# Moving the hand-over of kernel-slice splitting between the Vector and Pool engines in a fused embedding, pair-interaction and MLP tower

A Trainium2 kernel in raw Bass, reviewed for correctness before it was run.

## The reference

~~~python
import numpy as np
import jax
import jax.numpy as jnp
def _softmax(x, axis=-1):
    return jax.nn.softmax(x, axis=axis)
def _gelu(x):
    return jax.nn.gelu(x, approximate=True)
def _silu(x):
    return jax.nn.silu(x)
def _sigmoid(x):
    return jax.nn.sigmoid(x)
def _layernorm(x, axis=-1, eps=1e-05):
    m = jnp.mean(x, axis=axis, keepdims=True)
    v = jnp.var(x, axis=axis, keepdims=True)
    return (x - m) / jnp.sqrt(v + eps)
def _scatter_add(tgt, idx, src, axis=0):
    return tgt.at[idx].add(src)
def _segment_sum(src, seg, n):
    return jax.ops.segment_sum(src, seg, n)
kernel_name = 'mk_dlrm_tower_d1_rec_r8_5889e6'
def setup_inputs(seed: int=0):
    np.random.seed(seed)
    _w = jnp.asarray
    def _rec_inputs():
        import jax
        import jax.numpy as jnp
        _tk = jax.random.key(seed)
        dense_ctx = jax.random.normal(jax.random.fold_in(_tk, 190), (512, 16), jnp.float32)
        ids = jnp.stack([jax.random.randint(jax.random.fold_in(_tk, 200 + f), (512,), 0, v, jnp.int32) for f, v in enumerate([1250, 1250, 12500, 1250, 12500, 1250, 12500, 1250, 1000, 12500, 125000, 1250, 1250, 12500, 12500, 125000, 1250, 1000, 1250, 125000, 1250, 1000, 1250, 12500, 1250, 1250, 1250, 1250, 1250, 1250, 1250, 1250])], axis=1)
        tbl_0 = 0.05 * jax.random.normal(jax.random.fold_in(_tk, 500 + 0), (1250, 64), jnp.float32)
        tbl_1 = 0.05 * jax.random.normal(jax.random.fold_in(_tk, 500 + 1), (1250, 64), jnp.float32)
        tbl_2 = 0.05 * jax.random.normal(jax.random.fold_in(_tk, 500 + 2), (12500, 64), jnp.float32)
        tbl_3 = 0.05 * jax.random.normal(jax.random.fold_in(_tk, 500 + 3), (1250, 64), jnp.float32)
        tbl_4 = 0.05 * jax.random.normal(jax.random.fold_in(_tk, 500 + 4), (12500, 64), jnp.float32)
        tbl_5 = 0.05 * jax.random.normal(jax.random.fold_in(_tk, 500 + 5), (1250, 64), jnp.float32)
        tbl_6 = 0.05 * jax.random.normal(jax.random.fold_in(_tk, 500 + 6), (12500, 64), jnp.float32)
        tbl_7 = 0.05 * jax.random.normal(jax.random.fold_in(_tk, 500 + 7), (1250, 64), jnp.float32)
        tbl_8 = 0.05 * jax.random.normal(jax.random.fold_in(_tk, 500 + 8), (1000, 64), jnp.float32)
        tbl_9 = 0.05 * jax.random.normal(jax.random.fold_in(_tk, 500 + 9), (12500, 64), jnp.float32)
        tbl_10 = 0.05 * jax.random.normal(jax.random.fold_in(_tk, 500 + 10), (125000, 64), jnp.float32)
        tbl_11 = 0.05 * jax.random.normal(jax.random.fold_in(_tk, 500 + 11), (1250, 64), jnp.float32)
        tbl_12 = 0.05 * jax.random.normal(jax.random.fold_in(_tk, 500 + 12), (1250, 64), jnp.float32)
        tbl_13 = 0.05 * jax.random.normal(jax.random.fold_in(_tk, 500 + 13), (12500, 64), jnp.float32)
        tbl_14 = 0.05 * jax.random.normal(jax.random.fold_in(_tk, 500 + 14), (12500, 64), jnp.float32)
        tbl_15 = 0.05 * jax.random.normal(jax.random.fold_in(_tk, 500 + 15), (125000, 64), jnp.float32)
        tbl_16 = 0.05 * jax.random.normal(jax.random.fold_in(_tk, 500 + 16), (1250, 64), jnp.float32)
        tbl_17 = 0.05 * jax.random.normal(jax.random.fold_in(_tk, 500 + 17), (1000, 64), jnp.float32)
        tbl_18 = 0.05 * jax.random.normal(jax.random.fold_in(_tk, 500 + 18), (1250, 64), jnp.float32)
        tbl_19 = 0.05 * jax.random.normal(jax.random.fold_in(_tk, 500 + 19), (125000, 64), jnp.float32)
        tbl_20 = 0.05 * jax.random.normal(jax.random.fold_in(_tk, 500 + 20), (1250, 64), jnp.float32)
        tbl_21 = 0.05 * jax.random.normal(jax.random.fold_in(_tk, 500 + 21), (1000, 64), jnp.float32)
        tbl_22 = 0.05 * jax.random.normal(jax.random.fold_in(_tk, 500 + 22), (1250, 64), jnp.float32)
        tbl_23 = 0.05 * jax.random.normal(jax.random.fold_in(_tk, 500 + 23), (12500, 64), jnp.float32)
        tbl_24 = 0.05 * jax.random.normal(jax.random.fold_in(_tk, 500 + 24), (1250, 64), jnp.float32)
        tbl_25 = 0.05 * jax.random.normal(jax.random.fold_in(_tk, 500 + 25), (1250, 64), jnp.float32)
        tbl_26 = 0.05 * jax.random.normal(jax.random.fold_in(_tk, 500 + 26), (1250, 64), jnp.float32)
        tbl_27 = 0.05 * jax.random.normal(jax.random.fold_in(_tk, 500 + 27), (1250, 64), jnp.float32)
        tbl_28 = 0.05 * jax.random.normal(jax.random.fold_in(_tk, 500 + 28), (1250, 64), jnp.float32)
        tbl_29 = 0.05 * jax.random.normal(jax.random.fold_in(_tk, 500 + 29), (1250, 64), jnp.float32)
        tbl_30 = 0.05 * jax.random.normal(jax.random.fold_in(_tk, 500 + 30), (1250, 64), jnp.float32)
        tbl_31 = 0.05 * jax.random.normal(jax.random.fold_in(_tk, 500 + 31), (1250, 64), jnp.float32)
        _rk = jax.random.fold_in(_tk, 7)
        W_top1 = 0.0606339 * jax.random.normal(jax.random.fold_in(_tk, 801), (272, 512), jnp.float32)
        W_top2 = 0.0441942 * jax.random.normal(jax.random.fold_in(_tk, 802), (512, 256), jnp.float32)
        W_top3 = 0.0625 * jax.random.normal(jax.random.fold_in(_tk, 803), (256, 1), jnp.float32)
        b_top1 = jnp.zeros((512,), jnp.float32)
        b_top2 = jnp.zeros((256,), jnp.float32)
        return (dense_ctx, ids, tbl_0, tbl_1, tbl_2, tbl_3, tbl_4, tbl_5, tbl_6, tbl_7, tbl_8, tbl_9, tbl_10, tbl_11, tbl_12, tbl_13, tbl_14, tbl_15, tbl_16, tbl_17, tbl_18, tbl_19, tbl_20, tbl_21, tbl_22, tbl_23, tbl_24, tbl_25, tbl_26, tbl_27, tbl_28, tbl_29, tbl_30, tbl_31, W_top1, b_top1, W_top2, b_top2, W_top3)
    dense_ctx, ids, tbl_0, tbl_1, tbl_2, tbl_3, tbl_4, tbl_5, tbl_6, tbl_7, tbl_8, tbl_9, tbl_10, tbl_11, tbl_12, tbl_13, tbl_14, tbl_15, tbl_16, tbl_17, tbl_18, tbl_19, tbl_20, tbl_21, tbl_22, tbl_23, tbl_24, tbl_25, tbl_26, tbl_27, tbl_28, tbl_29, tbl_30, tbl_31, W_top1, b_top1, W_top2, b_top2, W_top3 = _rec_inputs()
    def _L0_rec_setup():
        import jax, jax.numpy as jnp
        import numpy as np
        EMB_DIM = 64
        NUM_FIELDS = 32
        NUM_PAIRS = NUM_FIELDS * (NUM_FIELDS - 1) // 2
        D1 = 256
        BATCH = 256
        key = jax.random.key(seed)
        k1, k2, k3 = jax.random.split(key, 3)
        feat_emb = jax.random.normal(k1, (BATCH, NUM_FIELDS, EMB_DIM), dtype=jnp.float32)
        lim_k = float(np.sqrt(6.0 / (EMB_DIM + EMB_DIM)))
        kernel = jax.random.uniform(k2, (EMB_DIM, NUM_PAIRS, EMB_DIM), minval=-lim_k, maxval=lim_k, dtype=jnp.float32)
        lim_w = float(np.sqrt(6.0 / (NUM_PAIRS + D1)))
        W = jax.random.uniform(k3, (D1, NUM_PAIRS), minval=-lim_w, maxval=lim_w, dtype=jnp.float32)
        b = jnp.zeros((D1,), dtype=jnp.float32)
        return {'feat_emb': feat_emb, 'kernel': kernel, 'W': W, 'b': b}
    _L0_rec_all = _L0_rec_setup()
    _L0_rec_in = {k: v for k, v in _L0_rec_all.items() if k in ('kernel', 'W', 'b')}
    del _L0_rec_all
    return {'dense_ctx': dense_ctx, 'ids': ids, 'tbl_0': tbl_0, 'tbl_1': tbl_1, 'tbl_2': tbl_2, 'tbl_3': tbl_3, 'tbl_4': tbl_4, 'tbl_5': tbl_5, 'tbl_6': tbl_6, 'tbl_7': tbl_7, 'tbl_8': tbl_8, 'tbl_9': tbl_9, 'tbl_10': tbl_10, 'tbl_11': tbl_11, 'tbl_12': tbl_12, 'tbl_13': tbl_13, 'tbl_14': tbl_14, 'tbl_15': tbl_15, 'tbl_16': tbl_16, 'tbl_17': tbl_17, 'tbl_18': tbl_18, 'tbl_19': tbl_19, 'tbl_20': tbl_20, 'tbl_21': tbl_21, 'tbl_22': tbl_22, 'tbl_23': tbl_23, 'tbl_24': tbl_24, 'tbl_25': tbl_25, 'tbl_26': tbl_26, 'tbl_27': tbl_27, 'tbl_28': tbl_28, 'tbl_29': tbl_29, 'tbl_30': tbl_30, 'tbl_31': tbl_31, 'W_top1': W_top1, 'b_top1': b_top1, 'W_top2': W_top2, 'b_top2': b_top2, 'W_top3': W_top3, 'L0_rec_kernel': _L0_rec_in['kernel'], 'L0_rec_W': _L0_rec_in['W'], 'L0_rec_b': _L0_rec_in['b']}
def reference(dense_ctx, ids, tbl_0, tbl_1, tbl_2, tbl_3, tbl_4, tbl_5, tbl_6, tbl_7, tbl_8, tbl_9, tbl_10, tbl_11, tbl_12, tbl_13, tbl_14, tbl_15, tbl_16, tbl_17, tbl_18, tbl_19, tbl_20, tbl_21, tbl_22, tbl_23, tbl_24, tbl_25, tbl_26, tbl_27, tbl_28, tbl_29, tbl_30, tbl_31, W_top1, b_top1, W_top2, b_top2, W_top3, L0_rec_kernel, L0_rec_W, L0_rec_b):
    import jax
    import jax.numpy as jnp
    def _L0_rec_ref(feat_emb, kernel, W, b):
        import jax, jax.numpy as jnp
        import numpy as np
        EMB_DIM = 64
        NUM_FIELDS = 32
        NUM_PAIRS = NUM_FIELDS * (NUM_FIELDS - 1) // 2
        D1 = 256
        BATCH = 256
        num_fields = feat_emb.shape[1]
        rows, cols = np.triu_indices(num_fields, k=1)
        p = feat_emb[:, rows, :]
        q = feat_emb[:, cols, :]
        pij = jnp.einsum('bpe,dpe,bpd->bp', p, kernel, q)
        return pij @ W.T + b
    e = jnp.stack([tbl_0[ids[:, 0]], tbl_1[ids[:, 1]], tbl_2[ids[:, 2]], tbl_3[ids[:, 3]], tbl_4[ids[:, 4]], tbl_5[ids[:, 5]], tbl_6[ids[:, 6]], tbl_7[ids[:, 7]], tbl_8[ids[:, 8]], tbl_9[ids[:, 9]], tbl_10[ids[:, 10]], tbl_11[ids[:, 11]], tbl_12[ids[:, 12]], tbl_13[ids[:, 13]], tbl_14[ids[:, 14]], tbl_15[ids[:, 15]], tbl_16[ids[:, 16]], tbl_17[ids[:, 17]], tbl_18[ids[:, 18]], tbl_19[ids[:, 19]], tbl_20[ids[:, 20]], tbl_21[ids[:, 21]], tbl_22[ids[:, 22]], tbl_23[ids[:, 23]], tbl_24[ids[:, 24]], tbl_25[ids[:, 25]], tbl_26[ids[:, 26]], tbl_27[ids[:, 27]], tbl_28[ids[:, 28]], tbl_29[ids[:, 29]], tbl_30[ids[:, 30]], tbl_31[ids[:, 31]]], axis=1)
    z = _L0_rec_ref(e, L0_rec_kernel, L0_rec_W, L0_rec_b)
    z = z.reshape(z.shape[0], -1)
    h = jnp.concatenate([z, dense_ctx], axis=1)
    h = jnp.maximum(h @ W_top1 + b_top1, 0.0)
    h = jnp.maximum(h @ W_top2 + b_top2, 0.0)
    y = h @ W_top3
    return y
_drawn_inputs = setup_inputs
def setup_inputs(seed=0):
    import zlib
    import numpy as np
    out = dict(_drawn_inputs(seed))
    spreads = {'b_top1': (0.0, 0.1), 'b_top2': (0.0, 0.1), 'L0_rec_b': (0.0, 0.1)}
    factors = {'tbl_0': 3.544,
     'tbl_1': 3.084,
     'tbl_2': 3.098,
     'tbl_3': 3.146,
     'tbl_4': 3.324,
     'tbl_5': 3.166,
     'tbl_6': 3.274,
     'tbl_7': 3.158,
     'tbl_8': 3.543,
     'tbl_9': 3.114,
     'tbl_10': 3.307,
     'tbl_11': 3.13,
     'tbl_12': 3.101,
     'tbl_13': 3.432,
     'tbl_14': 3.234,
     'tbl_15': 3.398,
     'tbl_16': 3.589,
     'tbl_17': 3.242,
     'tbl_18': 3.342,
     'tbl_19': 3.062,
     'tbl_20': 3.251,
     'tbl_21': 3.523,
     'tbl_22': 3.643,
     'tbl_23': 2.97,
     'tbl_24': 3.563,
     'tbl_25': 3.021,
     'tbl_26': 3.108,
     'tbl_27': 3.375,
     'tbl_28': 3.229,
     'tbl_29': 3.384,
     'tbl_30': 3.373,
     'tbl_31': 3.405}
    for name, (base, spread) in spreads.items():
        noise = np.random.default_rng([zlib.crc32(name.encode()), seed]).standard_normal(out[name].shape)
        drawn = base * np.exp(spread * noise) if base else spread * noise
        out[name] = jnp.asarray(drawn.astype(out[name].dtype))
    for name, factor in factors.items():
        out[name] = (out[name] * factor).astype(out[name].dtype)
    return out
~~~

## The kernel before

This version passed the check below.

~~~python
from contextlib import ExitStack
import concourse.bass as bass
from concourse import mybir
F32 = mybir.dt.float32
F32R = mybir.dt.float32r
U32 = mybir.dt.uint32
I32 = mybir.dt.int32
ALU = mybir.AluOpType
ACT = mybir.ActivationFunctionType
P = 128
BATCH = 512
FIELDS = 32
EMB = 64
D1 = 256
CTX = 16
H1, H2 = 512, 256
BT = BATCH // P
CHUNKS = FIELDS // 2
CHUNK_ORDER = list(range(CHUNKS))
FIELD = [2 * k + f for k in CHUNK_ORDER for f in range(2)]
ONE_HOT = (0, )
FIELDS_FIRST = [0, 1]
V_ROWS = 125
SPLITS_FIRST = 1
OH_RING = 4
TILES = [(c, i) for c in range(CHUNKS) for i in range(2 * c + 1)]
NT = len(TILES)
GROUPS = NT // 2
COLS = 4
SLOTS = 16
WIN = COLS * SLOTS
WINS = NT // WIN
KS = 8
SLICES = NT // KS
K_RAW = 3
K_RING = 8
POOL_FROM = 10
EARLY = 3
VECTOR_LEAD = 24
POOL_LEAD = 40
T_RING = 3
LEAD = 4
E_RING = 3
G_RING = 4
LATE = SLICES - 8
CTX_ROWS = 96
PROD_RING = 4
def pair_index(i, j):
    return i * FIELDS - i * (i + 1) // 2 + (j - i - 1)
GATHERED = [c for c in range(CHUNKS) if c not in ONE_HOT]
FIELDS_ORDER = FIELDS_FIRST + [c for c in range(CHUNKS) if c not in FIELDS_FIRST]
def last_group(c):
    return ((c + 1) ** 2 - 1) // 2
def plan():
    steps, slices, chunks = [], 0, 0
    for g in range(GROUPS):
        room = (2 * g - KS) // KS + K_RING
        while chunks < CHUNKS and (chunks < len(FIELDS_FIRST) or
                                   chunks * chunks - min(LEAD, max(0, 2 * chunks - 2)) <= 2 * g + 1):
            early = EARLY * (chunks - 1) // 2 if chunks >= len(FIELDS_FIRST) else SPLITS_FIRST if chunks else 0
            while slices < min(POOL_FROM, room, early):
                steps.append(("split", slices))
                slices += 1
            c = FIELDS_ORDER[chunks]
            steps.append(("one_hot" if c in ONE_HOT else "fields", c))
            chunks += 1
        while slices < SLICES and KS * slices <= 2 * g + 1 + KS:
            steps.append(("split", slices))
            slices += 1
        steps.append(("group", g))
        lead = VECTOR_LEAD if slices < POOL_FROM else POOL_LEAD
        if g % 4 == 3 and slices < min(SLICES, room, (2 * g + lead) // KS):
            steps.append(("split", slices))
            slices += 1
    return steps
def build(nc, ids, ids_t, iota, pick, tables, kern, w_pairs, b_int, ctx_rows, w_ctx_rows, w1, b1, w2, b2, w3, ident, selector, out):
    steps = plan()
    with ExitStack() as ctx:
        def sb(name, shape, dt=F32):
            return ctx.enter_context(nc.sbuf_tensor(name, shape, dt))
        def sem(name):
            return ctx.enter_context(nc.semaphore(name))
        ids_sb = sb("ids_sb", [P, BT, FIELDS], U32)
        gathered = sb("gathered", [P, G_RING, BT, 2 * EMB])
        table_raw = sb("table_raw", [V_ROWS, 2, 10 * EMB])
        table_split = sb("table_split", [V_ROWS, 2, 10, 2 * EMB], F32R)
        one_hot = sb("one_hot", [V_ROWS, OH_RING, BATCH], F32R)
        iota_sb = sb("iota_sb", list(iota.shape))
        pick_sb = sb("pick_sb", [P, 3 * EMB], F32R)
        x_split = sb("x_split", [P, FIELDS, BATCH], F32R)
        partner = sb("partner", [P, E_RING, BATCH])
        k_raw = sb("k_raw", [P, K_RAW, KS * P])
        k_hi = sb("k_hi", [P, K_RING, KS, P], F32R)
        k_lo = sb("k_lo", [P, K_RING, KS, P], F32R)
        prod = sb("prod", [P, PROD_RING, 2, BATCH])
        pair_sums = sb("pair_sums", [P, WINS, BATCH])
        ids_raw, ids_f = pair_sums[0:V_ROWS, 0:2].bitcast(I32), pair_sums[0:V_ROWS, 2:4]
        ident_sb = sb("ident_sb", [P, P])
        sel_sb = sb("sel_sb", [P, 2 * 32 - 2])
        w_pairs_raw = k_raw[:, 0, :].rearrange("p (w n) -> p w n", n=D1)
        ctx_split = sb("ctx_split", [CTX_ROWS, BATCH], F32R)
        w_ctx_split = sb("w_ctx_split", [CTX_ROWS, H1], F32R)
        w1_sb = gathered[:, 0:2].rearrange("p r t n -> p (r t n)").rearrange("p (k n) -> p k n", n=H1)
        w2_sb = gathered[:, 2:4].rearrange("p r t n -> p (r t n)").rearrange("p (k n) -> p k n", n=H2)
        w3_sb = sb("w3_sb", [P, H2 // P])
        b_int_sb = sb("b_int_sb", [P, D1 // P])
        b1_sb = sb("b1_sb", [P, H1 // P])
        b2_sb = sb("b2_sb", [P, H2 // P])
        h1_sb = prod[:, 0:2].rearrange("p a b n -> p (a b) n")
        h2_sb, y_sb = prod[:, 2], prod[0:1, 3, 0]
        pick_raw = prod[:, 2, 0, 0:3 * EMB]
        ctx_raw, w_ctx_raw = prod[0:CTX_ROWS, 3, 0], prod[0:CTX_ROWS, 3, 1]
        def late(s, n):
            return [k[:, s % K_RING].rearrange("p k m -> p (k m)").rearrange("p (a n) -> p a n", n=n)
                    for k in (k_hi, k_lo)]
        w1_hi, w1_lo = late(LATE, H1)
        wp_hi, wp_lo = late(LATE + 1, D1)
        sums_hi, sums_lo = zip(*(late(LATE + 2 + k, BATCH) for k in range(2)))
        z_hi, z_lo = late(LATE + 4, BATCH)
        t_ps = ctx.enter_context(nc.psum_tensor("t_ps", [P, T_RING, 2, BATCH], F32))
        tp_ps = ctx.enter_context(nc.psum_tensor("tp_ps", [P, BATCH], F32))
        sum_ps = ctx.enter_context(nc.psum_tensor("sum_ps", [P, BATCH], F32))
        ids_in = sem("ids_in")
        ident_in = sem("ident_in")
        top_in = sem("top_in")
        ctx_in = sem("ctx_in")
        pick_in = sem("pick_in")
        iota_in = sem("iota_in")
        pick_ready = sem("pick_ready")
        ctx_rounded = sem("ctx_rounded")
        ctx_ready = sem("ctx_ready")
        late_rounded = sem("late_rounded")
        late_ready = sem("late_ready")
        last_rounded = sem("last_rounded")
        last_ready = sem("last_ready")
        z_rounded = sem("z_rounded")
        late_in = sem("late_in")
        raw_in = [sem(f"raw_in{r}") for r in range(K_RAW)]
        rows_in = [sem(f"rows_in{r}") for r in range(G_RING)]
        k_rounded = sem("k_rounded")
        k_ready_v = sem("k_ready_v")
        k_ready_p = sem("k_ready_p")
        def wait_split(engine, s):
            if s < POOL_FROM:
                engine.wait_ge(k_ready_v, s + 1)
            else:
                engine.wait_ge(k_ready_p, s - POOL_FROM + 1)
        turned = sem("turned")
        table_in = [sem(f"table_in{k}") for k in range(2)]
        table_rounded = sem("table_rounded")
        table_ready = sem("table_ready")
        one_hot_ready = sem("one_hot_ready")
        one_hot_used = sem("one_hot_used")
        rows_picked = sem("rows_picked")
        x_kept = sem("x_kept")
        small, before = [], 0
        for c in [c for c in FIELDS_ORDER if c in ONE_HOT]:
            for f in range(2):
                per = tables[FIELD[2 * c + f]].shape[0] // V_ROWS
                small.append((FIELD[2 * c + f], per, 0 if per == 10 else 10, before))
                before += per
        def small_of(c, f):
            return 2 * [c for c in FIELDS_ORDER if c in ONE_HOT].index(c) + f
        def load_small(engine, k):
            field, per, _, _ = small[k]
            if k >= 2:
                engine.wait_ge(table_ready, k - 1)
            engine.dma_start(table_raw[:, k % 2, 0:per * EMB],
                             tables[field].rearrange("(p r) e -> p (r e)", r=per)).then_inc(table_in[k % 2], 16)
            engine.dma_start(ids_raw[:, k % 2, :], ids_t[field:field + 1, :].broadcast_to([V_ROWS, BATCH])
                             ).then_inc(table_in[k % 2], 16)
        def wait_bank(engine, c):
            k = FIELDS_ORDER.index(c)
            if k >= 1:
                last = FIELDS_ORDER[k - 1]
                if last in ONE_HOT:
                    engine.wait_ge(partner_ready, k)
                else:
                    engine.wait_ge(high_ready, 2 * GATHERED.index(last) + 2)
        def wait_x(engine, c):
            gathered_by = len([a for a in GATHERED if a <= c])
            picked_by = len([a for a in ONE_HOT if a <= c])
            if gathered_by:
                engine.wait_ge(low_ready, 2 * gathered_by)
            if picked_by:
                engine.wait_ge(x_kept, 2 * picked_by)
        high_ready = sem("high_ready")
        low_ready = sem("low_ready")
        partner_ready = sem("partner_ready")
        t_ready = sem("t_ready")
        prod_ready = sem("prod_ready")
        prod_used = sem("prod_used")
        window_kept = sem("window_kept")
        z_done = sem("z_done")
        z_kept = sem("z_kept")
        h1_done = sem("h1_done")
        h1_kept_a = sem("h1_kept_a")
        h1_kept_v = sem("h1_kept_v")
        h2_done = sem("h2_done")
        h2_kept_a = sem("h2_kept_a")
        h2_kept_v = sem("h2_kept_v")
        y_done = sem("y_done")
        y_kept = sem("y_kept")
        stored = sem("stored")
        block = ctx.enter_context(nc.Block())
        TOP = [
               (w3_sb[:], w3), (b_int_sb[:], b_int), (b1_sb[:], b1), (b2_sb[:], b2)]
        n_top = 16 * len(TOP)
        def late_splits():
            yield w1_hi, w1_lo, w1_sb
            yield wp_hi, wp_lo, w_pairs_raw
            yield sums_hi[0], sums_lo[0], pair_sums[:, 0:2]
            yield sums_hi[1][:, 0:1], sums_lo[1][:, 0:1], pair_sums[:, 2:3]
        @block.sync
        def _(sp):
            sp.dma_start(ids_sb[:], ids.bitcast(U32).rearrange("(t p) f -> p t f", p=P)).then_inc(ids_in, 16)
            def load_slice(s):
                if s >= K_RAW:
                    wait_split(sp, s - K_RAW)
                for half in range(2):
                    sp.dma_start(k_raw[half * EMB:(half + 1) * EMB, s % K_RAW, :],
                                 kern[:, s * KS * P:(s + 1) * KS * P]).then_inc(raw_in[s % K_RAW], 16)
            load_small(sp, 0)
            sp.dma_start(iota_sb[:], iota).then_inc(iota_in, 16)
            load_small(sp, 1)
            sp.dma_start(ident_sb[:], ident).then_inc(ident_in, 16)
            sp.dma_start(sel_sb[:], selector).then_inc(ident_in, 16)
            sp.dma_start(ctx_raw, ctx_rows).then_inc(ctx_in, 16)
            sp.dma_start(w_ctx_raw, w_ctx_rows).then_inc(ctx_in, 16)
            sp.dma_start(pick_raw, pick).then_inc(pick_in, 16)
            for s in range(SLICES):
                load_slice(s)
                if s == K_RING:
                    for dst, src in TOP:
                        sp.dma_start(dst, src).then_inc(top_in, 16)
            wait_split(sp, SLICES - 1)
            sp.dma_start(w_pairs_raw, w_pairs).then_inc(late_in, 16)
            sp.wait_ge(turned, len(GATHERED))
            sp.dma_start(w1_sb, w1[0:D1].rearrange("(k p) n -> p k n", p=P)).then_inc(late_in, 16)
            sp.dma_start(w2_sb, w2.rearrange("(k p) n -> p k n", p=P)).then_inc(late_in, 16)
            sp.wait_ge(y_kept, 1)
            sp.dma_start(out.rearrange("b a -> a b"), y_sb).then_inc(stored, 16)
            sp.wait_ge(stored, 16)
        @block.gpsimd
        def _(pool):
            pool.wait_ge(ids_in, 16)
            def gather(n):
                if n >= G_RING:
                    pool.wait_ge(turned, n - G_RING + 1)
                for f in range(2):
                    field = FIELD[2 * GATHERED[n] + f]
                    for t in range(BT):
                        pool.indirect_dma_start(
                            gathered[:, n % G_RING, t, f * EMB:(f + 1) * EMB], None, tables[field],
                            bass.IndirectOffsetOnAxis(ap=ids_sb[:, t, field:field + 1], axis=0),
                        ).then_inc(rows_in[n % G_RING], 16)
            for n in range(G_RING - 1):
                gather(n)
            for kind, n in steps:
                if kind == "fields" and GATHERED.index(n) + G_RING - 1 < len(GATHERED):
                    gather(GATHERED.index(n) + G_RING - 1)
                if kind == "split" and n >= POOL_FROM:
                    pool.wait_ge(k_rounded, n + 1)
                    hi = k_hi[:, n % K_RING].rearrange("p k m -> p (k m)")
                    lo = k_lo[:, n % K_RING].rearrange("p k m -> p (k m)")
                    pool.tensor_tensor(lo, k_raw[:, n % K_RAW, :], hi.bitcast(F32), ALU.subtract).then_inc(k_ready_p, 1)
            for n, (hi, lo, whole) in enumerate(late_splits()):
                pool.wait_ge(late_rounded, n + 1)
                pool.tensor_tensor(lo, whole, hi.bitcast(F32), ALU.subtract).then_inc(late_ready, 1)
        @block.tensor
        def _(pe):
            def turn(c):
                n = GATHERED.index(c)
                if n == 0:
                    pe.wait_ge(ident_in, 32)
                pe.wait_ge(rows_in[n % G_RING], 2 * BT * 16 * (n // G_RING + 1))
                wait_bank(pe, c)
                for t in range(BT):
                    mm = pe.transpose(tp_ps[:, t * P:(t + 1) * P], gathered[:, n % G_RING, t], ident_sb[:])
                mm.then_inc(turned, 1)
            def pick_rows(c):
                wait_bank(pe, c)
                for f in range(2):
                    k = small_of(c, f)
                    _, per, _, first = small[k]
                    pe.wait_ge(table_ready, k + 1)
                    if f == 1:
                        pe.wait_ge(x_kept, k)
                    for r in range(per):
                        pe.wait_ge(one_hot_ready, first + r + 1)
                        pe.matmul(tp_ps[:], table_split[:, k % 2, r, :], one_hot[:, (first + r) % OH_RING, :],
                                  start=(r == 0), stop=(r == per - 1)).then_inc(one_hot_used, 1)
                pe.wait_ge(x_kept, k + 1)
                if k == 1:
                    pe.wait_ge(pick_ready, 1)
                pe.matmul(tp_ps[:], pick_sb[:, EMB:3 * EMB], x_split[:, 2 * c, :], start=True, stop=False)
                pe.matmul(tp_ps[:], pick_sb[:, 0:2 * EMB], x_split[:, 2 * c + 1, :], start=False,
                          stop=True).then_inc(rows_picked, 1)
            def products(g):
                if g >= T_RING:
                    pe.wait_ge(prod_ready, g - T_RING + 1)
                for h in range(2):
                    t = 2 * g + h
                    c, i = TILES[t]
                    s, k = t // KS, t % KS
                    if t % KS == 0:
                        wait_split(pe, s)
                    if i == 0 or (i == 1 and h == 0):
                        wait_x(pe, c)
                    pe.matmul(t_ps[:, g % T_RING, h, :], k_hi[:, s % K_RING, k, :], x_split[:, i, :], start=True, stop=False)
                    mm = pe.matmul(t_ps[:, g % T_RING, h, :], k_lo[:, s % K_RING, k, :], x_split[:, i, :],
                                   start=False, stop=True)
                mm.then_inc(t_ready, 1)
            def reduce(q):
                w, k = q // SLOTS, q % SLOTS
                pe.wait_ge(prod_ready, 2 * q + 2)
                if k == 0 and w >= 1:
                    pe.wait_ge(window_kept, w)
                for j in range(COLS):
                    t = COLS * q + j
                    mm = pe.matmul(sum_ps[32 * j:32 * j + 32, :], sel_sb[:, 30 - 2 * k:62 - 2 * k],
                                   prod[:, (t // 2) % PROD_RING, t % 2, :], start=(k == 0), stop=(k == SLOTS - 1),
                                   tile_position=(0, 32 * j))
                mm.then_inc(prod_used, 1)
            for kind, n in steps:
                if kind == "fields":
                    turn(n)
                if kind == "one_hot":
                    pick_rows(n)
                if kind == "group":
                    products(n)
                    if n % 2 == 1 and n >= 3:
                        reduce((n - 3) // 2)
            def three(out, w_hi, w_lo, x_hi, x_lo, start, stop):
                pe.matmul(out, w_hi, x_hi, start=start, stop=False)
                pe.matmul(out, w_hi, x_lo, start=False, stop=False)
                return pe.matmul(out, w_lo, x_hi, start=False, stop=stop)
            z_ps = t_ps[:, (GROUPS - 3) % T_RING]
            def z_windows(windows):
                for m in range(D1 // P):
                    for w in windows:
                        cols = slice(m * P, (m + 1) * P)
                        mm = three(z_ps[:, m, :], wp_hi[:, w, cols], wp_lo[:, w, cols], sums_hi[w // 2][:, w % 2, :],
                                   sums_lo[w // 2][:, w % 2, :], start=(w == 0), stop=(w == WINS - 1))
                    if w == WINS - 1:
                        mm.then_inc(z_done, 1)
            pe.wait_ge(late_ready, 4)
            pe.wait_ge(prod_ready, GROUPS - 2)
            z_windows(range(WINS - 1))
            reduce(GROUPS // 2 - 1)
            h1_ps = [t_ps[:, g % T_RING, h, :] for g in (GROUPS - 2, GROUPS - 1) for h in range(2)]
            pe.wait_ge(ctx_ready, 2)
            for n in range(H1 // P):
                pe.matmul(h1_ps[n], w_ctx_split[:, n * P:(n + 1) * P], ctx_split[:], start=True, stop=False)
            pe.wait_ge(last_ready, 1)
            z_windows([WINS - 1])
            for n, m in [(0, 0), (1, 0), (0, 1), (1, 1), (2, 0), (2, 1), (3, 0), (3, 1)]:
                if n == 0:
                    pe.wait_ge(z_kept, m + 1)
                cols = slice(n * P, (n + 1) * P)
                mm = three(h1_ps[n], w1_hi[:, m, cols], w1_lo[:, m, cols], z_hi[:, m, :], z_lo[:, m, :],
                           start=False, stop=(m == 1))
                if m == 1:
                    mm.then_inc(h1_done, 1)
            h2_ps = [tp_ps[:], sum_ps[:]]
            for m in range(H1 // P):
                pe.wait_ge(h1_kept_a if m % 2 == 0 else h1_kept_v, m // 2 + 1)
                for n in range(H2 // P):
                    mm = pe.matmul(h2_ps[n], w2_sb[:, m, n * P:(n + 1) * P], h1_sb[:, m, :],
                                   start=(m == 0), stop=(m == H1 // P - 1))
                    if m == H1 // P - 1:
                        mm.then_inc(h2_done, 1)
            for m in range(H2 // P):
                pe.wait_ge(h2_kept_a if m == 0 else h2_kept_v, 1)
                mm = pe.matmul(z_ps[0:1, 0, :], w3_sb[:, m:m + 1], h2_sb[:, m, :], start=(m == 0),
                               stop=(m == H2 // P - 1))
            mm.then_inc(y_done, 1)
        @block.scalar
        def _(act):
            def keep_window(w):
                act.wait_ge(prod_used, SLOTS * (w + 1))
                act.copy(pair_sums[:, w, :], sum_ps[:]).then_inc(window_kept, 1)
            def round_small(k):
                _, per, _, _ = small[k]
                act.wait_ge(table_in[k % 2], 32 * (k // 2 + 1))
                act.copy(ids_f[:, k % 2, :], ids_raw[:, k % 2, :])
                act.copy(table_split[:, k % 2, 0:per, 0:EMB],
                         table_raw[:, k % 2, 0:per * EMB].rearrange("p (r e) -> p r e", e=EMB)
                         ).then_inc(table_rounded, 1)
            for k in range(min(2, len(small))):
                round_small(k)
            if len(small) > 2:
                load_small(act, 2)
            act.wait_ge(pick_in, 16)
            act.copy(pick_sb[:], pick_raw).then_inc(pick_ready, 1)
            act.wait_ge(ctx_in, 32)
            act.copy(ctx_split[:], ctx_raw).then_inc(ctx_rounded, 1)
            act.copy(w_ctx_split[:], w_ctx_raw).then_inc(ctx_rounded, 1)
            for kind, n in steps:
                if kind == "split":
                    act.wait_ge(raw_in[n % K_RAW], 32 * (n // K_RAW + 1))
                    if n >= K_RING:
                        act.wait_ge(t_ready, (n - K_RING + 1) * KS // 2)
                    act.copy(k_hi[:, n % K_RING].rearrange("p k m -> p (k m)"), k_raw[:, n % K_RAW, :]).then_inc(k_rounded, 1)
                if kind == "one_hot":
                    for f in range(2):
                        k = small_of(n, f)
                        act.wait_ge(one_hot_used, small[k][3] + small[k][1])
                        act.copy(x_split[:, 2 * n + f, :], tp_ps[:]).then_inc(x_kept, 1)
                        if k + 2 < len(small):
                            round_small(k + 2)
                            if k + 3 < len(small) and k + 3 >= 3:
                                load_small(act, k + 3)
                    act.wait_ge(rows_picked, small_of(n, 1) // 2 + 1)
                if kind == "fields":
                    act.wait_ge(turned, GATHERED.index(n) + 1)
                if kind in ("fields", "one_hot"):
                    if n >= E_RING:
                        act.wait_ge(prod_ready, last_group(n - E_RING) + 1)
                    act.copy(partner[:, n % E_RING, :], tp_ps[:]).then_inc(partner_ready, 1)
                if kind == "fields":
                    for f in range(2):
                        rows = slice(f * EMB, (f + 1) * EMB)
                        act.copy(x_split[rows, 2 * n + f, :], tp_ps[rows, :]).then_inc(high_ready, 1)
                if kind == "group" and n % 2 == 1 and n >= 3 and (n - 3) // 2 % SLOTS == SLOTS - 1 and n < GROUPS - 1:
                    keep_window((n - 3) // 2 // SLOTS)
                if kind == "group" and n == LATE * KS // 2 + 20:
                    act.wait_ge(late_in, 48)
                    act.wait_ge(top_in, n_top)
                    act.wait_ge(t_ready, (LATE + 5) * KS // 2)
                    for hi, _, whole in late_splits():
                        act.copy(hi, whole).then_inc(late_rounded, 1)
            act.wait_ge(prod_used, SLOTS * WINS)
            act.copy(sums_hi[1][:, 1, :], sum_ps[:]).then_inc(last_rounded, 1)
            for m in range(2):
                act.wait_ge(z_done, m + 1)
                act.activation(z_hi[:, m, :], t_ps[:, (GROUPS - 3) % T_RING, m, :], ACT.Identity,
                               bias=b_int_sb[:, m:m + 1]).then_inc(z_rounded, 1)
            for m in (0, 2):
                act.wait_ge(h1_done, m + 1)
                act.activation(h1_sb[:, m, :], t_ps[:, (GROUPS - 2 + m // 2) % T_RING, m % 2, :], ACT.Relu,
                               bias=b1_sb[:, m:m + 1]).then_inc(h1_kept_a, 1)
            act.wait_ge(h2_done, 1)
            act.activation(h2_sb[:, 0, :], tp_ps[:], ACT.Relu, bias=b2_sb[:, 0:1]).then_inc(h2_kept_a, 1)
            act.wait_ge(y_done, 1)
            act.copy(y_sb, t_ps[0:1, (GROUPS - 3) % T_RING, 0, :]).then_inc(y_kept, 1)
        @block.vector
        def _(dve):
            dve.wait_ge(iota_in, 16)
            for kind, n in steps:
                if kind == "split" and n < POOL_FROM:
                    dve.wait_ge(k_rounded, n + 1)
                    hi = k_hi[:, n % K_RING].rearrange("p k m -> p (k m)")
                    lo = k_lo[:, n % K_RING].rearrange("p k m -> p (k m)")
                    dve.tensor_tensor(lo, k_raw[:, n % K_RAW, :], hi.bitcast(F32), ALU.subtract).then_inc(k_ready_v, 1)
                if kind == "one_hot":
                    for f in range(2):
                        k = small_of(n, f)
                        _, per, column, first = small[k]
                        dve.wait_ge(table_rounded, k + 1)
                        dve.tensor_tensor(table_split[:, k % 2, 0:per, EMB:],
                                          table_raw[:, k % 2, 0:per * EMB].rearrange("p (r e) -> p r e", e=EMB),
                                          table_split[:, k % 2, 0:per, 0:EMB].bitcast(F32),
                                          ALU.subtract).then_inc(table_ready, 1)
                        for r in range(per):
                            if first + r >= OH_RING:
                                dve.wait_ge(one_hot_used, first + r - OH_RING + 1)
                            dve.tensor_scalar(one_hot[:, (first + r) % OH_RING, :], ids_f[:, k % 2, :],
                                              iota_sb[:, column + r:column + r + 1], None,
                                              ALU.is_equal).then_inc(one_hot_ready, 1)
                if kind == "fields":
                    for f in range(2):
                        dve.wait_ge(high_ready, 2 * GATHERED.index(n) + f + 1)
                        rows, other = slice(f * EMB, (f + 1) * EMB), slice((1 - f) * EMB, (2 - f) * EMB)
                        dve.tensor_tensor(x_split[other, 2 * n + f, :], partner[rows, n % E_RING, :],
                                          x_split[rows, 2 * n + f, :].bitcast(F32), ALU.subtract).then_inc(low_ready, 1)
                if kind == "group":
                    if n == 0:
                        for k, (parts, raw, row) in enumerate([(ctx_split, ctx_raw, 32), (w_ctx_split, w_ctx_raw, 64)]):
                            dve.wait_ge(ctx_rounded, k + 1)
                            low = parts[row:row + CTX, :]
                            dve.tensor_tensor(low, raw[row:row + CTX, :], low.bitcast(F32), ALU.subtract).then_inc(ctx_ready, 1)
                    c0, c1 = TILES[2 * n][0], TILES[2 * n + 1][0]
                    dve.wait_ge(t_ready, n + 1)
                    if n >= PROD_RING:
                        dve.wait_ge(prod_used, (n - PROD_RING) // 2 + 1)
                    dve.wait_ge(partner_ready, FIELDS_ORDER.index(c1) + 1)
                    a, b = c0 % E_RING, c1 % E_RING
                    q = partner[:, a:a + 1, :].broadcast_to([P, 2, BATCH])
                    if b == a + 1:
                        q = partner[:, a:b + 1, :]
                    if b < a:
                        q = partner[:, ::-(E_RING - 1), :]
                    dve.tensor_tensor(prod[:, n % PROD_RING], t_ps[:, n % T_RING], q, ALU.mult).then_inc(prod_ready, 1)
            dve.wait_ge(last_rounded, 1)
            dve.tensor_tensor(sums_lo[1][:, 1, :], sum_ps[:], sums_hi[1][:, 1, :].bitcast(F32),
                              ALU.subtract).then_inc(last_ready, 1)
            dve.wait_ge(top_in, n_top)
            for m in range(2):
                dve.wait_ge(z_rounded, m + 1)
                dve.scalar_tensor_tensor(out=z_lo[:, m, :], in0=t_ps[:, (GROUPS - 3) % T_RING, m, :],
                                         scalar=b_int_sb[:, m:m + 1], in1=z_hi[:, m, :].bitcast(F32), op0=ALU.add,
                                         op1=ALU.subtract).then_inc(z_kept, 1)
            for m in (1, 3):
                dve.wait_ge(h1_done, m + 1)
                dve.tensor_scalar(h1_sb[:, m, :], t_ps[:, (GROUPS - 2 + m // 2) % T_RING, m % 2, :], b1_sb[:, m:m + 1],
                                  0.0, ALU.add, ALU.max).then_inc(h1_kept_v, 1)
            dve.wait_ge(h2_done, 2)
            dve.tensor_scalar(h2_sb[:, 1, :], sum_ps[:], b2_sb[:, 1:2], 0.0, ALU.add, ALU.max).then_inc(h2_kept_v, 1)
def kernel(**inputs):
    import numpy as np
    import concourse.bacc as bacc
    from concourse.bass_utils import run_bass_kernel_spmd
    kern = np.asarray(inputs["L0_rec_kernel"])
    w = np.asarray(inputs["L0_rec_W"])
    kern_tiles = np.zeros((EMB, NT, 2, EMB), kern.dtype)
    w_pairs = np.zeros((P, WINS, D1), w.dtype)
    for t, (c, i) in enumerate(TILES):
        for h in range(2):
            j = 2 * c + h
            if i < j:
                a, b = FIELD[i], FIELD[j]
                pair = pair_index(min(a, b), max(a, b))
                kern_tiles[:, t, h, :] = kern[:, pair, :].T if a < b else kern[:, pair, :]
                q, k = t // COLS, t // COLS % SLOTS
                w_pairs[32 * (t % COLS) + 2 * k + h, q // SLOTS, :] = w[:, pair]
    def three_times(rows):
        out = np.zeros((CTX_ROWS, rows.shape[1]), rows.dtype)
        for k in range(3):
            out[32 * k:32 * k + CTX] = rows
        return out
    selector = np.zeros((P, 62), np.float32)
    selector[0:EMB, 30] = 1
    selector[EMB:P, 31] = 1
    row_numbers = [np.arange(V_ROWS)[:, None] * per + np.arange(per) for per in (10, 8)]
    pick = np.zeros((P, 3 * EMB), np.float32)
    pick[np.arange(P), EMB + np.arange(P) % EMB] = 1
    arrays = {
        "ids_t": np.asarray(inputs["ids"]).T,
        "iota": np.concatenate(row_numbers, axis=1).astype(np.float32),
        "pick": pick,
        "ids": np.asarray(inputs["ids"]),
        **{f"tbl_{f}": np.asarray(inputs[f"tbl_{f}"]) for f in range(FIELDS)},
        "kern": kern_tiles.reshape(EMB, NT * P),
        "w_pairs": w_pairs,
        "b_int": np.asarray(inputs["L0_rec_b"]).reshape(-1, P).T,
        "ctx_rows": three_times(np.asarray(inputs["dense_ctx"]).T),
        "w_ctx_rows": three_times(np.asarray(inputs["W_top1"])[D1:]),
        "w1": np.asarray(inputs["W_top1"]),
        "b1": np.asarray(inputs["b_top1"]).reshape(-1, P).T,
        "w2": np.asarray(inputs["W_top2"]),
        "b2": np.asarray(inputs["b_top2"]).reshape(-1, P).T,
        "w3": np.asarray(inputs["W_top3"]).reshape(-1, P).T,
        "ident": np.eye(P, dtype=np.float32),
        "selector": selector,
    }
    nc = bacc.Bacc("TRN2", target_bir_lowering=False, num_devices=1)
    arrays = {f"in_{name}": np.ascontiguousarray(a) for name, a in arrays.items()}
    aps = {name[3:]: nc.dram_tensor(name, a.shape, mybir.dt.from_np(a.dtype), kind="ExternalInput").ap()
           for name, a in arrays.items()}
    tables = [aps.pop(f"tbl_{f}") for f in range(FIELDS)]
    out = nc.dram_tensor("out_y", (BATCH, 1), F32, kind="ExternalOutput").ap()
    build(nc, tables=tables, out=out, **aps)
    return run_bass_kernel_spmd(nc, [arrays], core_ids=[0]).results[0]["out_y"]
~~~

## The change

Each of the 32 interaction-kernel slices is split into a rounded high part on the Scalar engine and a low remainder on either the Vector or the Pool engine. The change raises `POOL_FROM` from 10 to 16, so the Vector engine computes the low parts of slices 0 to 15 and Pool takes the last 16. This relieves Pool, which also issues the indirect gathers. The shared `plan()` and `wait_split` both read the constant, so every engine moves to the new split consistently.

~~~diff
--- before.py
+++ after.py
@@ -33,9 +33,9 @@
 KS = 8
 SLICES = NT // KS
 K_RAW = 3
 K_RING = 8
-POOL_FROM = 10
+POOL_FROM = 16
 EARLY = 3
 VECTOR_LEAD = 24
 POOL_LEAD = 40
 T_RING = 3
~~~

## The check

The check is the build for the chip, then a run in the instruction-level simulator with its race detector on. The run must end, and the outputs must be finite and agree with the reference within bounds. The ways it can end:

A. it passes
B. a data race: two accesses to the same memory (SBUF, PSUM or DRAM) that nothing orders, a PSUM bank conflict among them
C. a semaphore race: a wait that different increments can meet, or an increment or clear that is not ordered with a wait and can change what the wait sees
D. deadlock or hang: instructions wait on each other for ever, whether the build finds the cycle, the simulator stops, or the run times out
E. NaN or inf turns up in an output or on the way
F. wrong values: finite, but they differ from the reference by more than the check allows
G. a read of memory that was never written or still holds another tile's data, or an access out of bounds
H. the build refuses the kernel: no space, an operand or instruction that the hardware rules do not allow, or a check of the builder such as low-precision accumulation
I. the chip stops the program with an error

## The review, before the run

The constant feeds three things: which engine runs each low split, which semaphore `wait_split` uses, and the step order that `plan()` gives to every engine except SP. The third carries the most risk.

**Data hazards on the slice rings: safe.**
- `k_hi`: the Scalar engine rewrites slot n%8 after `act.wait_ge(t_ready, (n - K_RING + 1) * KS // 2)`, so PE has finished slice n-8.
- `k_lo`: Vector or Pool writes after `k_rounded >= n + 1`, which inherits that wait. Slices 10 to 15 on Vector follow the chain slices 8 and 9 already used.
- `k_raw`: the load of slice s waits `wait_split(sp, s - K_RAW)`, and the low split it waits for comes after the high copy.

**Counts: safe.** `k_ready_v` reaches 16 and `k_ready_p` reaches 16. `wait_split(31)` asks for `31 - 16 + 1 = 16`.

**Ring room: safe.** `room` is g//4 + 7. An early split placed before group g therefore waits for at most g-4 groups of `t_ready`, all earlier in the order.

**Unchanged paths: safe.** Gathers, `tp_ps` hand-over, `partner`, `prod`, the window copies and the PSUM banks do not depend on the constant. Operand shapes, dtypes and arithmetic are the same.

**Step order near the end: the least trusted place.** At `n == LATE * KS // 2 + 20`, that is group 116, the Scalar engine runs `act.wait_ge(late_in, 48)`. SP issues the first `late_in` DMA only after `wait_split(sp, SLICES - 1)`, which is slice 31's low part. That needs the Scalar engine's own `k_rounded` increment for slice 31. The plan must therefore place split 31 before the step of group 116.

Write g = 4k+3 for the groups that may add a lead split.
- `plan()` adds at most one split per such group, exactly the rate at which slices are consumed. A larger `POOL_LEAD` raises the ceiling but cannot recover lost lead.
- The forced loop, `KS * slices <= 2 * g + 1 + KS`, only keeps a minimum.

Before the change:
- Ten slices are planned at g=30, when chunk 8's early bound is 10. The Pool lead then applies.
- At g=31 (k=7), 10 < (62+40)//8 = 12, so the count becomes 11, which is k+4.
- It stays k+4, so at g=115 (k=28) the count is 32. Split 31 lands just before group 116, with nothing to spare.

After the change:
- The count is again 10 at g=30, but `slices < POOL_FROM` keeps `VECTOR_LEAD`.
- At g=31, 10 < (62+24)//8 = 10 is false, so no split is added.
- g=35 gives 11. Chunk 9 at g=38 has an early bound of 12, giving 12. g=39 adds none.
- g=43 gives 13, g=47 gives 14, g=51 gives 15, and g=55 (k=13) gives 16. The count is now k+3.
- Chunk 10's early bound is 13 and chunk 11's is 15, so neither helps. From chunk 12 on the bound is capped at 16.
- With the Pool lead, g=59 gives 17, and one more follows every four groups. At g=115 the count is 31: only splits 0 to 30.
- At g=116 the forced loop tests 8·31 = 248 <= 241, which is false. Split 31 is placed after group 119.

The cycle then closes:
- The Scalar engine stops in the step of group 116, waiting for `late_in`.
- SP waits for `k_ready_p >= 16`.
- Pool waits for `k_rounded >= 32`.
- Only the Scalar engine's split 31, behind its own blocked wait, can supply that.
- PE runs on to group 124, whose first tile is 248, and stops in `wait_split(pe, 31)`. Vector then waits for `t_ready`.

The other waits of that late step do not matter: `top_in` is loaded early, and `t_ready >= 116` is reachable. No line provides another increment of `late_in`.

Nothing earlier looks able to fail. The build only sees valid instructions, and the race orderings are intact up to the stall.

Chances: A 4%, B 2%, C 1%, D 90%, E 0.5%, F 1%, G 0.5%, H 0.5%, I 0.5%.

Forecast: D.

## The result

The version deadlocked.

~~~text
DeadlockException: Deadlock detected!
simulate(): machine quiescent with 45 timeline(s) still parked — deadlock:
  core 0 I-161: parked on SemWait { wait: SyncWait { sync_type: semaphore, id: 124, ant_name: Some("k_ready_p"), wait_mode: sem_ge_imm, wait_value: Some(16), wait_reg: None }, receive_overhead_ns: 0 }
  core 0 I-1727: parked on DeviceAcquire { device: Engine { engine: PE, component: WAIT_STAGE }, role: OTHER, parts: DeviceParts { mask: 65535, mode: 0 } }
  core 0 I-1727: parked on SemWait { wait: SyncWait { sync_type: semaphore, id: 124, ant_name: Some("k_ready_p"), wait_mode: sem_ge_imm, wait_value: Some(16), wait_reg: None }, receive_overhead_ns: 29 }
  core 0 I-1728: parked on DeviceAcquire { device: Engine { engine: PE, component: WAIT_STAGE }, role: OTHER, parts: DeviceParts { mask: 65535, mode: 0 } }
  core 0 I-1729: parked on DeviceAcquire { device: Engine { engine: PE, component: WAIT_STAGE }, role: OTHER, parts: DeviceParts { mask: 65535, mode: 0 } }
  core 0 I-1730: parked on DeviceAcquire { device: Engine { engine: PE, component: WAIT_STAGE }, role: OTHER, parts: DeviceParts { mask: 65535, mode: 0 } }
  core 0 I-1732: parked on DeviceAcquire { device: Engine { engine: PE, component: WAIT_STAGE }, role: OTHER, parts: DeviceParts { mask: 65535, mode: 0 } }
  core 0 I-1733: parked on DeviceAcquire { device: Engine { engine: PE, component: WAIT_STAGE }, role: OTHER, parts: DeviceParts { mask: 65535, mode: 0 } }
  core 0 I-1734: parked on DeviceAcquire { device: Engine { engine: PE, component: WAIT_STAGE }, role: OTHER, parts: DeviceParts { mask: 65535, mode: 0 } }
  core 0 I-1735: parked on DeviceAcquire { device: Engine { engine: PE, component: WAIT_STAGE }, role: OTHER, parts: DeviceParts { mask: 65535, mode: 0 } }
  core 0 I-1743: parked on DeviceAcquire { device: Engine { engine: PE, component: ISSUE_QUEUE }, role: OTHER, parts: DeviceParts { mask: 65535, mode: 0 } }
  core 0 I-2020: parked on SemWait { wait: SyncWait { sync_type: semaphore, id: 114, ant_name: Some("late_in"), wait_mode: sem_ge_imm, wait_va
~~~

## The repair

A later version passed the same check. Against the failing version:

~~~diff
--- before.py
+++ after.py
@@ -34,23 +34,28 @@
 SLICES = NT // KS
 K_RAW = 3
 K_RING = 8
-POOL_FROM = 16
+POOL_FROM = 12
 EARLY = 3
 VECTOR_LEAD = 24
 POOL_LEAD = 40
+REDUCE_LAG = 2
 T_RING = 3
 LEAD = 4
 E_RING = 3
 G_RING = 4
 LATE = SLICES - 8
 CTX_ROWS = 96
-PROD_RING = 4
+REDUCE = 8
+PROD_RING = 8
 def pair_index(i, j):
     return i * FIELDS - i * (i + 1) // 2 + (j - i - 1)
 GATHERED = [c for c in range(CHUNKS) if c not in ONE_HOT]
 FIELDS_ORDER = FIELDS_FIRST + [c for c in range(CHUNKS) if c not in FIELDS_FIRST]
 def last_group(c):
     return ((c + 1) ** 2 - 1) // 2
+def reduced_after(g):
+    first = g - REDUCE_LAG - (REDUCE // 2 - 1)
+    return first // (REDUCE // 2) if first >= 0 and first % (REDUCE // 2) == 0 else None
 def plan():
     steps, slices, chunks = [], 0, 0
     for g in range(GROUPS):
@@ -83,11 +88,12 @@
         ids_sb = sb("ids_sb", [P, BT, FIELDS], U32)
         gathered = sb("gathered", [P, G_RING, BT, 2 * EMB])
         table_raw = sb("table_raw", [V_ROWS, 2, 10 * EMB])
-        table_split = sb("table_split", [V_ROWS, 2, 10, 2 * EMB], F32R)
-        one_hot = sb("one_hot", [V_ROWS, OH_RING, BATCH], F32R)
         iota_sb = sb("iota_sb", list(iota.shape))
         pick_sb = sb("pick_sb", [P, 3 * EMB], F32R)
         x_split = sb("x_split", [P, FIELDS, BATCH], F32R)
+        table_split = x_split[0:V_ROWS, FIELDS - OH_RING - 5:FIELDS - OH_RING].rearrange(
+            "p f b -> p (f b)").rearrange("p (k r e) -> p k r e", k=2, e=2 * EMB)
+        one_hot = x_split[0:V_ROWS, FIELDS - OH_RING:FIELDS]
         partner = sb("partner", [P, E_RING, BATCH])
         k_raw = sb("k_raw", [P, K_RAW, KS * P])
         k_hi = sb("k_hi", [P, K_RING, KS, P], F32R)
@@ -108,8 +114,8 @@
         b2_sb = sb("b2_sb", [P, H2 // P])
         h1_sb = prod[:, 0:2].rearrange("p a b n -> p (a b) n")
         h2_sb, y_sb = prod[:, 2], prod[0:1, 3, 0]
-        pick_raw = prod[:, 2, 0, 0:3 * EMB]
-        ctx_raw, w_ctx_raw = prod[0:CTX_ROWS, 3, 0], prod[0:CTX_ROWS, 3, 1]
+        pick_raw = prod[:, PROD_RING - 2, 0, 0:3 * EMB]
+        ctx_raw, w_ctx_raw = [prod[0:CTX_ROWS, PROD_RING - 1, k] for k in range(2)]
         def late(s, n):
             return [k[:, s % K_RING].rearrange("p k m -> p (k m)").rearrange("p (a n) -> p a n", n=n)
                     for k in (k_hi, k_lo)]
@@ -312,12 +318,12 @@
                                    start=False, stop=True)
                 mm.then_inc(t_ready, 1)
             def reduce(q):
-                w, k = q // SLOTS, q % SLOTS
-                pe.wait_ge(prod_ready, 2 * q + 2)
-                if k == 0 and w >= 1:
+                w = q * REDUCE // WIN
+                pe.wait_ge(prod_ready, (q + 1) * REDUCE // 2)
+                if q * REDUCE % WIN == 0 and w >= 1:
                     pe.wait_ge(window_kept, w)
-                for j in range(COLS):
-                    t = COLS * q + j
+                for t in range(q * REDUCE, (q + 1) * REDUCE):
+                    j, k = t % COLS, t // COLS % SLOTS
                     mm = pe.matmul(sum_ps[32 * j:32 * j + 32, :], sel_sb[:, 30 - 2 * k:62 - 2 * k],
                                    prod[:, (t // 2) % PROD_RING, t % 2, :], start=(k == 0), stop=(k == SLOTS - 1),
                                    tile_position=(0, 32 * j))
@@ -329,8 +335,8 @@
                     pick_rows(n)
                 if kind == "group":
                     products(n)
-                    if n % 2 == 1 and n >= 3:
-                        reduce((n - 3) // 2)
+                    if reduced_after(n) is not None:
+                        reduce(reduced_after(n))
             def three(out, w_hi, w_lo, x_hi, x_lo, start, stop):
                 pe.matmul(out, w_hi, x_hi, start=start, stop=False)
                 pe.matmul(out, w_hi, x_lo, start=False, stop=False)
@@ -347,7 +353,7 @@
             pe.wait_ge(late_ready, 4)
             pe.wait_ge(prod_ready, GROUPS - 2)
             z_windows(range(WINS - 1))
-            reduce(GROUPS // 2 - 1)
+            reduce(NT // REDUCE - 1)
             h1_ps = [t_ps[:, g % T_RING, h, :] for g in (GROUPS - 2, GROUPS - 1) for h in range(2)]
             pe.wait_ge(ctx_ready, 2)
             for n in range(H1 // P):
@@ -378,7 +384,7 @@
         @block.scalar
         def _(act):
             def keep_window(w):
-                act.wait_ge(prod_used, SLOTS * (w + 1))
+                act.wait_ge(prod_used, WIN // REDUCE * (w + 1))
                 act.copy(pair_sums[:, w, :], sum_ps[:]).then_inc(window_kept, 1)
             def round_small(k):
                 _, per, _, _ = small[k]
@@ -422,15 +428,15 @@
                     for f in range(2):
                         rows = slice(f * EMB, (f + 1) * EMB)
                         act.copy(x_split[rows, 2 * n + f, :], tp_ps[rows, :]).then_inc(high_ready, 1)
-                if kind == "group" and n % 2 == 1 and n >= 3 and (n - 3) // 2 % SLOTS == SLOTS - 1 and n < GROUPS - 1:
-                    keep_window((n - 3) // 2 // SLOTS)
+                if kind == "group" and reduced_after(n) is not None and (reduced_after(n) + 1) * REDUCE % WIN == 0:
+                    keep_window(reduced_after(n) * REDUCE // WIN)
                 if kind == "group" and n == LATE * KS // 2 + 20:
                     act.wait_ge(late_in, 48)
                     act.wait_ge(top_in, n_top)
                     act.wait_ge(t_ready, (LATE + 5) * KS // 2)
                     for hi, _, whole in late_splits():
                         act.copy(hi, whole).then_inc(late_rounded, 1)
-            act.wait_ge(prod_used, SLOTS * WINS)
+            act.wait_ge(prod_used, NT // REDUCE)
             act.copy(sums_hi[1][:, 1, :], sum_ps[:]).then_inc(last_rounded, 1)
             for m in range(2):
                 act.wait_ge(z_done, m + 1)
@@ -483,7 +489,7 @@
                     c0, c1 = TILES[2 * n][0], TILES[2 * n + 1][0]
                     dve.wait_ge(t_ready, n + 1)
                     if n >= PROD_RING:
-                        dve.wait_ge(prod_used, (n - PROD_RING) // 2 + 1)
+                        dve.wait_ge(prod_used, (n - PROD_RING) // (REDUCE // 2) + 1)
                     dve.wait_ge(partner_ready, FIELDS_ORDER.index(c1) + 1)
                     a, b = c0 % E_RING, c1 % E_RING
                     q = partner[:, a:a + 1, :].broadcast_to([P, 2, BATCH])
~~~

## Which parts matter

Each of these was run through the same check:

- only the part of the repair at lines 37 to 41 (from `POOL_FROM = 16`) of the failing version: passed the check
- only the part of the repair at lines 86 to 112 (from `table_split = sb("table_split", [V_ROWS, 2, 10, 2 * EMB], F32R)`) of the failing version: deadlocked, as before

## Why

**Code order.** Every engine except SP walks the same list from `plan()`, so a step's position there is its position in each of those engines' programs; SP loads the slices in plain order.

- Scalar, step of group 116: `if kind == "group" and n == LATE * KS // 2 + 20:` (LATE is 24, so 96 + 20) runs `act.wait_ge(late_in, 48)`.
- SP: after all slice loads, `wait_split(sp, SLICES - 1)`, then the first of the three DMAs that raise `late_in`. With `POOL_FROM = 16` this waits for `k_ready_p` at 31 - 16 + 1 = 16.
- Pool: its split of slice 31 gives the sixteenth `k_ready_p`, after `pool.wait_ge(k_rounded, n + 1)`, that is 32.
- Scalar again: the 32nd `k_rounded` comes from its own step `("split", 31)`.

The program can therefore finish only if split 31 stands before group 116 in the list.

**Where the list puts it.** A group g = 4k+3 adds at most one split, up to `(2 * g + lead) // KS`, which is k+3 with `VECTOR_LEAD` and k+5 with `POOL_LEAD`. Both versions have 10 slices planned at g=30.

- `POOL_FROM = 10`: g=31 already uses the Pool lead and gives 11 = k+4. It stays k+4, so g=115 (k=28) gives 32, and split 31 comes just before group 116.
- `POOL_FROM = 16`: g=31 uses the Vector lead, and 10 < 86 // 8 = 10 is false. g=35 gives 11, chunk 9 at g=38 gives 12, g=39 adds none, and g=43 to g=55 give 13 to 16. The count is now k+3. The Pool lead from g=59 adds one per four groups and never recovers the lost one. g=115 gives 31, and split 31 falls after group 119.

So Scalar waits at group 116 for SP, SP for Pool, Pool for Scalar's `k_rounded`, and Scalar's increment lies behind its own wait.

**The message.** Only two waits ask `k_ready_p` for 16: SP's, and PE's `wait_split(pe, s)` at tile 248 (group 124). The tool shows two, one of them among instructions stuck in PE's stages. The `late_in` line is Scalar's, since the code has only that wait on it. The print is cut off, so the Pool and Vector waits are not seen.

**The repair.** The part at lines 37 to 41 passed alone. It sets `POOL_FROM = 12` and adds `REDUCE_LAG = 2`, which nothing else in the failing version reads; the constant is therefore the cure. With 12, g=35 gives 11, chunk 9's early bound gives 12 at g=38, and the Pool lead applies at g=39, giving 13 = k+4. Then g=115 gives 32 again.

This is a real cure for this plan, since the cycle is gone from the list. It leaves no spare group, though. By the same count 11, 13, 14 and 15 would end at k+3 and deadlock (not run).

The part at lines 86 to 112, which moves `table_split` and `one_hot` into `x_split` and restates the `prod` slots of `pick_raw` and `ctx_raw` through `PROD_RING`, deadlocked as before and has nothing to do with the fault. The reduction and `PROD_RING` changes were not run alone; they leave the list from `plan()` as it is.

A sturdier repair, not run: `w_pairs_raw` lies in `k_raw` slot 0, whose last user is slice 30, so SP could wait for split 30 in place of 31. The list of the failing version has that split right after group 115, before group 116.

## On a chip

It would hang on a chip as well: the three waits of Scalar, SP and Pool form a closed circle that no other increment can open. This rests on the code and on the Trainium skill, page "Debugging Trainium Hangs", which names an unsatisfiable set of semaphore waits as a cause of kernel hangs; no chip run is shown.

## The review in hindsight

The review forecast D, and the result was D. The deciding step was to treat `POOL_FROM` as an input to `plan()` and not only as a choice of engine: "The third carries the most risk." It then took a wait tied to a fixed group, `act.wait_ge(late_in, 48)` at group 116, followed it back through `wait_split(sp, SLICES - 1)` to Scalar's own split 31, and counted slices group by group for both values.

The count k+4 against k+3 is what settled it, and the remark that the version before passed "with nothing to spare" explains why a shift of one was enough. The waits it predicted for SP, PE and Scalar appear in the tool's list.

There is no real flaw. It tested the forced loop only at group 116 before placing split 31 after group 119; groups 117 to 119 give 243, 245 and 247, all below 248, so the placement holds.

## What to carry to other kernels

When a constant feeds a shared schedule, recompute the schedule to its end before trusting the local counts; here every semaphore total still matched, and only the order was wrong. Look for steps pinned to a fixed trip number that wait for something another engine releases late, and check that every step they depend on stands before them in the waiter's own program. Count the margin of the passing version too: here it was zero groups, so losing one split of lead was enough.
